# A change to a kernel

A Trainium2 kernel in raw Bass. Each change is traced through the code before it is run; then its result is given, and at the end why.

## The inputs

From the reference program:

~~~python
kernel_name = 'mk_cond_seq_d2_seqx_r4_29cc88'
~~~

The reference program's inputs, by name, type and shape:

~~~text
x: float32 [2, 1024, 288]
cond_1152: float32 [2, 288]
L0_cond_P: float32 [288, 64]
L0_cond_W: float32 [2016, 288]
L0_cond_b: float32 [2016]
L1_cond_qkv_w: float32 [288, 864]
L1_cond_qkv_b: float32 [864]
L1_cond_proj_w: float32 [288, 288]
L1_cond_proj_b: float32 [288]
L1_cond_fc1_w: float32 [288, 1152]
L1_cond_fc1_b: float32 [1152]
L1_cond_fc2_w: float32 [1152, 288]
L1_cond_fc2_b: float32 [288]
L1_cond_ada_w: float32 [288, 1728]
L1_cond_ada_b: float32 [1728]
~~~

## The kernel

This version passes the check below. Parts that the changes do not touch are left out, as marked.

~~~python
from contextlib import ExitStack
import concourse.bass as bass
from concourse import mybir
F32 = mybir.dt.float32
F16 = mybir.dt.float16
ALU = mybir.AluOpType
ACT = mybir.ActivationFunctionType
AX = mybir.AxisListType
B, T, D = 2, 1024, 288
R = 64
H, DH = 16, 18
MLP = 4 * D
P = 128
NT = B * T // P
CH = 512
NCH = B * T // CH
TPC = CH // P
BLK = ((0, 128), (128, 128), (256, 32))
NF = MLP // P
# ... lines 20 to 23 left out
FINE = 64.0
EPS = 1e-6
def build(nc, x, c, pmat, wskew, bskew, qkv_w, qkv_b, proj_w, proj_b, fc1_w, fc1_b, fc2_w, fc2_b, ada_w, ada_b, out):
    with ExitStack() as ctx:
        def sb(name, shape, dt=F32):
            return ctx.enter_context(nc.sbuf_tensor(name, shape, dt))
        def sem(name):
            return ctx.enter_context(nc.semaphore(name))
        psum = ctx.enter_context(nc.psum_tensor("psum", [P, 8, 512], F32))
        bank = [psum[:, i, :] for i in range(8)]
        X = sb("X", [P, NT, D])
# ... lines 35 to 40 stand in the diff
        o += 3 * D
        SW1 = big[:, o:o + 12 * D].rearrange("p (b n) -> p b n", b=3)
        o += 12 * D
        SCB = big[0:WROWS, o:o + 6 * D].rearrange("p (s b n) -> p s b n", s=3, b=B)
        o += 6 * D
        SB2 = big[0:1, o:o + D]
        assert o + D <= 22528 - 3 * B * T
        XT = big[:, 22528 - 3 * B * T:22528].rearrange("p (b t) -> p b t", b=3)
        stage = sb("stage", [P, 18 * D])
        SWQ = stage[:, 0:9 * D].rearrange("p (b n) -> p b n", b=3)
        SW2 = stage[:, 9 * D:18 * D].rearrange("p (b n) -> p b n", b=NF)
        CB = stage[0:WROWS, 9 * D:11 * D].rearrange("p (b n) -> p b n", b=B)
        JUNK = stage[0:WROWS, 11 * D:15 * D].rearrange("p (a n) -> p a n", a=4)
        WQ = sb("WQ", [P, 5, 3 * D], F16)
        WP = sb("WP", [P, 5, D], F16)
        W1 = sb("W1", [P, 5, MLP], F16)
        W2 = sb("W2", [P, 2, NF, D], F16)
        B2 = sb("B2", [1, 2, D], F16)
        GATE = sb("GATE", [P, 2, B, D])
        MOD = sb("MOD", [P, 4, 3, B])
        ident = sb("ident", [P, P])
        ones = sb("ones", [P, P])
        scratch = sb("scratch", [P, 9320])
        used = [0]
        def part(rows, *dims):
            n = 1
            for d in dims:
                n *= d
            a = scratch[0:rows, used[0]:used[0] + n]
            used[0] += n
            if len(dims) == 2:
                a = a.rearrange("p (a b) -> p a b", a=dims[0])
# ... lines 73 to 84 stand in the diff
        TWO = part(P, P)
        II = part(P, P)
        PS = part(P, 3, R)
        PT2 = part(P, D)
        CT = part(P, 3, B)
        SC = part(P, 3, 3, B)
        G = part(R, 2 * R)
        A = part(R, R)
        RI = part(R, R)
        SG = part(R, R)
        RHO = part(R, R)
        ROWS = part(R, 4, R)
        CG = part(R, R)
        CA = part(R, R)
        RA = part(R, R)
        DJ = part(R, 2, R)
        dg = part(R, 8)
        V2 = part(P, R)
        UP = part(R, B, R)
        NEGI = part(R, R)
        XX = part(P, 2 * R)
        YY = part(P, 2, 2 * R)
        T1 = part(P, R)
        NTs = part(P, R)
        ST = sb("ST", [P, 2, 8, NT])
        MV = sb("MV", [P, 2, NT, 2])
        BN = sb("BN", [P, 2, 6])
        FOUR = sb("FOUR", [1, P], F16)
        SELV = sb("SELV", [P, DH], F16)
# ... lines 114 to 126 stand in the diff
        assert o + 4 * CH <= 9320
        QKT = [big[:, 14336:22528].bitcast(F16).rearrange("p (w c) -> p w c", w=2),
               big[:, 0:8192].bitcast(F16).rearrange("p (w c) -> p w c", w=2)]
        VT = big[:, 8192:12288].bitcast(F16)
        E = big[:, 12288:12288 + 3 * CH].rearrange("p (a n) -> p a n", a=3)
        CST = big[:, 12288 + 3 * CH:14336].bitcast(F16)
        MASKQ, MASKK = CST[0:8, 0:CH], CST[0:9, CH:2 * CH]
        AO = stage[:, 0:NT * D].rearrange("p (b a e c d) -> p b a e c d", b=B, a=8, e=2, c=8)
        GT = [big[:, 0:NF * CH].bitcast(F16).rearrange("p (s f n) -> p s f n", s=2, f=NF),
              big[:, NF * CH:2 * NF * CH].bitcast(F16).rearrange("p (s f n) -> p s f n", s=2, f=NF)]
        G32 = big[:, 2 * NF * CH:2 * NF * CH + 2 * CH].rearrange("p (a n) -> p a n", a=2)
        YT = big[:, 2 * (NF + 1) * CH:2 * (NF + 1) * CH + 6 * D].rearrange("p (a n) -> p a n", a=6)
        vd = nc.dram_tensor("skew_entries", [B, NSKEW], F32, kind="Internal").ap()
        qkd = nc.dram_tensor("qkv_halves", [2, NCH, 3 * D, CH], F16, kind="Internal").ap()
# ... lines 141 to 149 left out
        v_sum, v_all, v_out_done, up_clear, up_in = sem("v_sum"), sem("v_all"), sem("v_out_done"), sem("up_clear"), sem("up_in")
# ... lines 151 to 155 left out
        fill_ready, fill_done = sem("fill_ready"), sem("fill_done")
# ... lines 157 to 160 left out
        delta_ready, x_rot = sem("delta_ready"), sem("x_rot")
        weights = sem("weights")
        mod_part = sem("mod_part")
        bn_s, stats, root2, scales = sem("bn_s"), sem("stats"), sem("root2"), sem("scales")
        ht_ones = sem("ht_ones")
        xn_ready, tr_ready, t32_ready, cast_done, split_done = (
            sem(n) for n in ("xn_ready", "tr_ready", "t32_ready", "cast_done", "split_done"))
        qk_ready, qk_high, qk_low = sem("qk_ready"), sem("qk_high"), sem("qk_low")
# ... lines 169 to 174 left out
        mx_ready, mx_used, mx_half = sem("mx_ready"), sem("mx_used"), sem("mx_half")
        s_ready, exp_done = sem("s_ready"), sem("exp_done")
        vg_psum, vg_ready, pv_ready, o_sum, o_norm = (sem(n) for n in ("vg_psum", "vg_ready", "pv_ready", "o_sum", "o_norm"))
        proj_ready, proj_mul, x_mid = sem("proj_ready"), sem("proj_mul"), sem("x_mid")
        fc1_ready, gelu_sb, g_high, g_low = sem("fc1_ready"), sem("gelu_sb"), sem("g_high"), sem("g_low")
# ... lines 180 to 185 stand in the diff
        EXPM = bank[6]
        MISC = bank[7]
        work = ["P'", (0, 0), (0, 1), (0, 2), (2, 0), (2, 1), (2, 2), (1, 0), (0, 3), (1, 1), (1, 2), (3, 0), (3, 1), (3, 2),
                "ada 0", "ada 1", (1, 3), "mod"]
        ADA_ROWS = ((0, 1, 3, 4), (2, 5))
        FG = len(work)
        NFILL = FG + 4
        XDONE = [work.index((i + 2, 2)) + 1 for i in range(2)]
        pieces = []
        for n, w in enumerate(work):
            pieces += [(n, p_) for p_ in range({"P'": 2, "mod": 1}.get(w, 4 if w[0] == "a" else 6 if w[1] == 3 else 4))]
        last_piece = {n: i for i, (n, _) in enumerate(pieces)}
        FIRST = 5
        PER = 2
        V_AT = 4
        V_PER = 2
        EXP_AT = 43
        NEXP = 3 + SQUARINGS
# ... lines 204 to 211 stand in the diff
        MT = [(126 * m, min(126, 3 * D - 126 * m)) for m in range(7)]
        NQ = len(MT)
        UNITS = 16 * NCH
        QSCALE = 8.0
        MROW = 16.0
        MASK = (240.0, -60000.0)
# ... lines 218 to 223 stand in the diff
            return QKT[n // 2][r:r + rows, w, 4 * u + g:4 * u + g + 64 * P - 63:64]
        block = ctx.enter_context(nc.Block())
        @block.sync
        def _(sp):
# ... lines 228 to 232 left out
            sp.dma_start(CB, c.unsqueeze(0).broadcast_to([WROWS, B, D])).then_inc(in_cb, 16)
            sp.dma_start(WL, wskew.rearrange("(p t) n -> p t n", p=WROWS)).then_inc(in_w, 16)
            for i in (0, 2, 1, 3):
                b, a = divmod(TPC * i, 8)
                sp.dma_start(X[:, TPC * i:TPC * i + TPC, :], x[b].rearrange("(p a) d -> p a d", a=8)[:, a:a + TPC, :]).then_inc(in_x[i], 16)
# ... lines 238 to 248 left out
            sp.wait_ge(v_all, 1)
# ... lines 250 to 260 left out
            def halves_out(n):
                for m, (f0, k) in enumerate(MT):
                    idx = NQ * n + m
                    sp.wait_ge(qk_low, idx + 1)
                    sp.dma_start(qkd[:, n, f0:f0 + k, :].rearrange("c f n -> f c n"), QS[0:k, idx % 4, :, :]).then_inc(qk_out[idx % 4], 16)
                for j in range(4):
                    sp.wait_ge(qk_out[j], 16 * len(range(j, NQ * (n + 1), 4)))
            def rows_in(dst, r, n, half, w, s_):
                sp.dma_start(dst[r:r + DH, :].rearrange("p (h c) -> p h c", h=H),
                             qkd[half, n, D * w:D * w + D, :].rearrange("(h d) c -> d h c", h=H)).then_inc(s_, 16)
            def qk_rows(n):
                for w, halves in ((0, (0, 1, 0)), (1, (0, 0, 1))):
                    for c_, half in enumerate(halves):
                        rows_in(QKT[n // 2][:, w, :], R * (n % 2) + DH * c_, n, half, w, qk_in[n])
            def v_rows(n):
                for half in range(2):
                    rows_in(VT, R * (n % 2) + DH * half, n, half, 2, v_in[n])
            def const_rows(n):
                r = R * (n % 2) + HALVES
                for w, k, src in ((0, 8, MASKQ), (1, 9, MASKK)):
                    sp.dma_start(QKT[n // 2][r:r + k, w, :].rearrange("p (h c) -> p h c", h=H),
                                 src.unsqueeze(1).broadcast_to([k, H, CH])).then_inc(att_rows[n // 2], 16)
# ... lines 283 to 287 left out
            sp.wait_ge(fill_done, NFILL)
# ... lines 289 to 311 left out
            for t in range(NT):
                sp.wait_ge(y_ready, t + 1)
                sp.dma_start(out[t // 8].rearrange("(p a) d -> p a d", a=8)[:, t % 8, :], YT[:, t % 6, :]).then_inc(y_out[t % 6], 16)
            for j in range(6):
                sp.wait_ge(y_out[j], 16 * len(range(j, NT, 6)))
        @block.gpsimd
        def _(pool):
            steps = [0]
            def chain(ins):
                steps[0] += 1
                ins.then_inc(pool_step, 1)
                pool.wait_ge(pool_step, steps[0])
            pool.memset(CT[:, :, :], 0.0).then_inc(ct_clear, 1)
            chain(pool.memset(ident[:, :], 0.0))
            chain(pool.memset(below[:, :], -1.0))
            chain(pool.affine_select(out=ident[:, :], in_=ident[:, :], compare_op=ALU.not_equal, fill=1.0, base=0,
                                     pattern=[[-1, P]], channel_multiplier=1))
            chain(pool.affine_select(out=below[:, :], in_=below[:, :], compare_op=ALU.is_gt, fill=0.0, base=0,
                                     pattern=[[-1, R]], channel_multiplier=1))
            chain(pool.memset(SC32[:, :, :], 0.0))
            chain(pool.memset(ones[:, :], 1.0))
            pool.tensor_copy(G[:, R:2 * R], ident[0:R, 0:R]).then_inc(consts, 1)
            pool.wait_ge(consts, 1)
            chain(pool.tensor_scalar(TWO[:, :], ident[:, :], 2.0, None, ALU.mult))
            chain(pool.tensor_scalar(NEGI[:, :], ident[0:R, 0:R], -1.0, None, ALU.mult))
            pool.memset(UP[:, :, :], 0.0).then_inc(up_clear, 1)
            for g in range(2):
                for h in range(2):
                    chain(pool.tensor_copy(II[R * g:R * g + R, R * h:R * h + R], ident[R * g:R * g + R, R * g:R * g + R]))
            pool.memset(MOD[:, :, :, :], 0.0).then_inc(consts, 1)
            pool.wait_ge(consts, 2)
            chain(pool.memset(lowrow[:, :], 0.0))
            chain(pool.memset(lowrow[64:P, :], -1.0))
            chain(pool.affine_select(out=lowrow[96:P, :], in_=lowrow[96:P, :], compare_op=ALU.not_equal, fill=0.0, base=0,
                                     pattern=[[0, 1]], channel_multiplier=1))
# ... lines 347 to 353 stand in the diff
                chain(pool.tensor_scalar(src[:, 0:2, :], src[:, 0:2, :], FINE, None, ALU.mult))
                chain(pool.tensor_copy(dst[:, 0:2, :], src[:, 0:2, :]))
                pool.tensor_tensor(dst[:, 2:4, :], src[:, 0:2, :], dst[:, 0:2, :], ALU.subtract).then_inc(weights, 1)
                r = slice(0, 98)
                chain(pool.tensor_scalar(src[r, 2, :], src[r, 2, :], FINE, None, ALU.mult))
                chain(pool.tensor_copy(dst[r, 4, :], src[r, 2, :]))
                chain(pool.tensor_scalar(dst[r, 4, :], dst[r, 4, :], lowrow[r, :], None, ALU.mult))
                pool.tensor_tensor(dst[r, 4, :], src[r, 2, :], dst[r, 4, :], ALU.add).then_inc(weights, 1)
            pool.wait_ge(in_w2, 32)
            chain(pool.tensor_scalar(SW2, SW2, FINE, None, ALU.mult))
            chain(pool.tensor_copy(W2[:, 0], SW2))
            pool.tensor_tensor(W2[:, 1], SW2, W2[:, 0], ALU.subtract).then_inc(weights, 1)
            chain(pool.tensor_scalar(SB2[:, :], SB2[:, :], FINE, None, ALU.mult))
            chain(pool.tensor_copy(B2[:, 0], SB2[:, :]))
            pool.tensor_tensor(B2[:, 1], SB2[:, :], B2[:, 0], ALU.subtract).then_inc(weights, 1)
            chain(pool.memset(MASKK, MROW))
            for dst, value, keep in ((MASKQ, MASK[0], ALU.is_equal), (MASKK[0:8], MASK[1], ALU.not_equal)):
                chain(pool.memset(dst, value))
                sel = pool.affine_select(out=dst.rearrange("p (m c) -> p m c", m=8), in_=dst.rearrange("p (m c) -> p m c", m=8),
                                         compare_op=keep, fill=0.0, base=0, pattern=[[-1, 8], [0, 64]], channel_multiplier=1)
                chain(sel) if dst is MASKQ else sel.then_inc(att_const, 1)
        @block.tensor
        def _(pe):
            pe.wait_ge(consts, 1)
            pe.wait_ge(in_p, 48)
            for b, (r0, n) in enumerate(BLK):
                mm = pe.matmul(MISC[0:R, 0:R], PS[0:n, b, :], PS[0:n, b, :], start=(b == 0), stop=(b == 2))
            mm.then_inc(gram, 1)
            def filler(n, p_):
                f = FILL[n % 2]
                if p_ == 0 and n >= 2:
                    pe.wait_ge(fill_done, n - 1)
                if work[n] == "P'":
                    for b, (r0, k) in enumerate(BLK):
                        mm = pe.matmul(f[R * p_:R * p_ + R, r0:r0 + k], PS[0:k, b, :], ident[0:k, 0:k], start=True, stop=True)
                elif work[n] == "mod":
                    pe.wait_ge(fill_done, work.index("ada 0") + 1)
                    for b, (r0, k) in enumerate(BLK):
                        mm = pe.transpose(f[0:k, P * b:P * b + P], AD[:, 0, r0:r0 + k], ident[:, :])
                elif work[n][0] == "a":
                    if p_ == 0:
# ... lines 395 to 397 left out
                    for j, v in enumerate(ADA_ROWS[int(work[n][-1])]):
                        o_, cols = f[32 * j:32 * j + 32, 0:D], slice(D * v, D * v + D)
                        if p_ < 3:
                            k = BLK[p_][1]
                            mm = pe.matmul(o_, SC32[0:k, p_, :], ADA[0:k, p_, cols], start=(p_ == 0), stop=False)
                        else:
                            mm = pe.matmul(o_, ones[0:1, 0:32], ADAB[:, cols], start=False, stop=True)
                elif work[n][1] < 3:
                    i, b = work[n]
                    if b == 0 and p_ == 0:
                        pe.wait_ge(in_x[i], 16)
                    r0, k = BLK[b]
                    mm = pe.transpose(f[0:k, P * p_:P * p_ + P], X[:, TPC * i + p_, r0:r0 + k], ident[:, :])
                else:
                    i = work[n][0]
                    if p_ == 0:
                        pe.wait_ge(fill_done, XDONE[i])
                    half, b = divmod(p_, 3)
                    r0, k = BLK[b]
                    for h in range(2):
                        c0 = CH * (i + 2 * h) + CH // 2 * half
                        mm = pe.matmul(f[R * h:R * h + R, CH // 2 * half:CH // 2 * (half + 1)], PS[0:k, b, :],
                                       XT[0:k, b, c0:c0 + CH // 2], start=(b == 0), stop=(b == 2))
                if pieces[last_piece[n]] == (n, p_):
                    mm.then_inc(fill_ready, 1)
            def gate(n):
                f = FILL[n % 2]
                pe.wait_ge(fill_done, max(n - 1, work.index("ada 1") + 1))
                g, b = divmod(n - FG, 2)
                row = 32 * g + b
                pe.matmul(f[:, 0:D], ident[0:R, row:row + 1].broadcast_to([R, P]), AD[0:R, 1, :], start=True, stop=True).then_inc(fill_ready, 1)
            def skew_matrix():
                pe.wait_ge(consts, 2)
                pe.wait_ge(up_in, 16 * (R - 1))
                for b in range(B):
                    o_ = EXPM[R * b:R * b + R, 0:R]
                    pe.matmul(o_, ident[0:R, 0:R], UP[:, b, :], start=True, stop=False)
                    mm = pe.matmul(o_, UP[:, b, :], NEGI[:, :], start=False, stop=True)
                mm.then_inc(skew_psum, 1)
            def exp_step(n):
# ... lines 438 to 441 left out
                for h in range(2):
                    cols = slice(R * h, R * h + R)
                    for b in range(B):
                        g = slice(R * b, R * b + R)
                        lhs = (XX if n < 3 else src)[g, R - R * h:2 * R - R * h]
                        mm = pe.matmul(EXPM[g, cols], lhs, src[g, cols], start=True, stop=True)
                mm.then_inc(exp_psum, 1)
            for k in range(R + LAG):
                if k < R:
# ... lines 451 to 453 left out
                    pe.matmul(PIV[k % 2][0:R, k:R + k + 1], ident[0:R, k:k + 1].broadcast_to([R, R]), G[:, k:R + k + 1],
# ... lines 455 to 458 left out
                for n, p_ in own[:1]:
                    filler(n, p_)
                j = k - LAG
                if 0 <= j < R - 1:
                    one = ident[0:R, j:j + 1].broadcast_to([R, R])
# ... lines 464 to 470 left out
                for n, p_ in own[1:]:
                    filler(n, p_)
# ... lines 473 to 477 left out
            for b in range(B):
                g = slice(R * b, R * b + R)
                mm = pe.matmul(EXPM[g, 0:R], last[g, R:2 * R], V2[g, :], start=True, stop=True)
            mm.then_inc(rot_psum, 1)
            pe.wait_ge(rot_sb, 1)
            for b in range(B):
                g = slice(R * b, R * b + R)
                mm = pe.matmul(MISC[g, 0:R], T1[g, :], V2[g, :], start=True, stop=True)
            mm.then_inc(rot_psum, 1)
            pe.wait_ge(rot_sb, 2)
            for b in range(B):
# ... lines 489 to 504 stand in the diff
                    if 3 * n + b >= 2:
                        pe.wait_ge(t32_ready, 3 * n + b - 1)
                    f = TRB[(3 * n + b) % 2]
                    for j in range(TPC):
                        rows = 96 if b == 2 else P
                        mm = pe.transpose(f[0:rows, P * j:P * j + P], XN[:, n % 2, j, r0:r0 + rows], ident[:, :])
                    mm.then_inc(tr_ready, 1)
            def qkv(n):
                pe.wait_ge(split_done, 3 * n + 3)
                if n == 0:
# ... lines 515 to 525 stand in the diff
                    turn(n + 1)
                qkv(n)
            def maxima(s_):
                n, u = divmod(s_, 16)
                if u == 0:
# ... lines 531 to 534 left out
                for g in range(4):
                    mm = pe.matmul(MXB[s_ % 2][:, P * g:P * g + P], operand(n, 0, u, g, MROWS), operand(n, 1, u, g, MROWS),
                                   start=True, stop=True)
                mm.then_inc(mx_ready, 1)
            def scores(s_):
# ... lines 540 to 544 left out
                for g in range(4):
                    mm = pe.matmul(SB[s_ % 2][:, P * g:P * g + P], operand(n, 1, u, g, MROWS + 1), operand(n, 0, u, g, MROWS + 1),
                                   start=True, stop=True)
                mm.then_inc(s_ready, 1)
            def v_groups(w):
# ... lines 550 to 555 left out
                for g in range(16):
                    mm = pe.matmul(VB[:, DH * g:DH * g + DH], VT[r:r + 2 * DH, 16 * q + g:16 * q + g + 64 * P - 63:64], SELV[r:r + 2 * DH, :],
                                   start=True, stop=True)
                mm.then_inc(vg_psum, 1)
            def values(s_):
                w, q = divmod(s_, 4)
                pe.wait_ge(exp_done, s_ + 1)
# ... lines 563 to 576 stand in the diff
                if s_ < UNITS:
# ... lines 578 to 587 stand in the diff
                    pe.wait_ge(weights, 4)
                for j in range(TPC):
                    t = TPC * (n - NCH) + j
                    if t >= 2:
                        pe.wait_ge(proj_mul, t - 1)
                    for p_, (a_, w_, r) in enumerate(PARTS):
                        mm = pe.matmul(QB[t % 2][:, 0:D], HT[0:r, n % 2, a_, P * j:P * j + P], WP[0:r, w_, :], start=(p_ == 0), stop=(p_ == 6))
                    mm.then_inc(proj_ready, 1)
# ... lines 596 to 600 left out
            def fc1(n):
                pe.wait_ge(split_done, 3 * n + 3)
                if n == 2 * NCH:
                    pe.wait_ge(weights, 6)
                for m in range(NF):
# ... lines 606 to 608 left out
                    for p_, (a_, w_, r) in enumerate(PARTS):
                        mm = pe.matmul(FB[idx % 3], W1[0:r, w_, P * m:P * m + P], HT[0:r, n % 2, a_, :], start=(p_ == 0), stop=(p_ == 6))
                    mm.then_inc(fc1_ready, 1)
            def fc2(n):
# ... lines 613 to 617 left out
                for j in range(TPC):
                    t = TPC * c_ + j
# ... lines 620 to 624 left out
                    for f in range(NF):
                        for a_, w_ in ((0, 0), (1, 0), (0, 1)):
                            mm = pe.matmul(YB[t % 2][:, 0:D], g[:, a_, f, cols], W2[:, w_, f, :], start=False, stop=(f == NF - 1 and w_ == 1))
                    mm.then_inc(fc2_ready, 1)
# ... lines 629 to 637 left out
        def _(act):
# ... lines 639 to 644 left out
            def fill_out(n):
                act.wait_ge(fill_ready, n + 1)
                f = FILL[n % 2]
                if n >= FG:
                    g, b = divmod(n - FG, 2)
                    cp = act.mul(GATE[:, g, b, :], f[:, 0:D], 1.0 / (FINE * FINE))
                elif work[n] == "P'":
                    cp = act.copy(PT2[:, :], f[:, 0:D])
                elif work[n] == "mod":
                    act.wait_ge(consts, 2)
                    fv = f[:, 0:3 * P].rearrange("p (m v b) -> p v m b", m=3, v=4)[:, :, :, 0:B]
                    for q in range(2):
                        cp = act.activation(MOD[:, q:4:2, 0:2, :], fv[:, q:4:2, 0:2, :], ACT.Copy, scale=FINE, bias=FINE * q)
                        for rep in range(3):
                            cp = act.activation(MOD[32 * rep:32 * rep + 32, q:4:2, 2, :], fv[0:32, q:4:2, 2, :], ACT.Copy, scale=FINE, bias=FINE * q)
                            if rep < 2 or q == 0:
                                cp.then_inc(mod_part, 1)
                elif work[n][0] == "a":
                    g = int(work[n][-1])
                    rows = 32 * len(ADA_ROWS[g])
                    cp = act.copy(AD[0:rows, g, :], f[0:rows, 0:D])
                else:
                    i, b = work[n]
                    if b < 3:
# ... lines 669 to 674 stand in the diff
                if k < R - 1:
                    act.wait_ge(piv_inv, k + 1)
                    act.activation(RHO[:, k:k + 1], RI[:, k:k + 1], ACT.Sqrt, scale=1.0).then_inc(rho_ready, 1)
                    act.wait_ge(rho_ready, k + 1)
                    act.wait_ge(g_new, k + 2)
# ... lines 680 to 682 left out
                for n, i in last_piece.items():
                    if FIRST + i // PER == k - 1:
                        fill_out(n)
                if k == EXP_AT:
                    act.wait_ge(skew_psum, 1)
                    for h in range(2):
# ... lines 689 to 699 stand in the diff
                    act.wait_ge(tr_ready, idx + 1)
                    if idx >= 2:
                        act.wait_ge(split_done, idx - 1)
                    rows = 96 if b == 2 else P
                    batch = (n % NCH) // 2
                    src, dst = TRB[idx % 2][0:rows, :], T32[0:rows, idx % 2, :]
                    if l == 0:
                        src = src.rearrange("p (a m v) -> p a m v", a=TPC, m=8)
                        dst = dst.rearrange("p (m a v) -> p a m v", a=TPC, m=8)
                    if l is None:
                        cp = act.mul(dst, src, FINE)
                    else:
                        cp = act.activation(dst, src, ACT.Identity,
                                            scale=MOD[0:rows, 2 * l + 1, b, batch:batch + 1], bias=MOD[0:rows, 2 * l, b, batch:batch + 1])
                    cp.then_inc(t32_ready, 1)
            def qkv_out(n):
                for m, (f0, k) in enumerate(MT):
                    idx = NQ * n + m
# ... lines 718 to 730 stand in the diff
                    act.wait_ge(pv_ready, s_ - 2)
# ... lines 732 to 750 stand in the diff
                    act.wait_ge(fc1_ready, idx + 1)
                    if idx >= 2:
                        act.wait_ge(g_low, idx - 1)
                    act.activation(G32[:, idx % 2, :], FB[idx % 3], ACT.Gelu, scale=1.0 / (FINE * FINE)).then_inc(gelu_sb, 1)
# ... lines 755 to 760 left out
        def _(dve):
# ... lines 762 to 767 left out
            def silu_cond():
                dve.wait_ge(silu_e, 1)
                dve.tensor_scalar(SC[:, 1], SC[:, 0], 1.0, None, ALU.add).then_inc(silu_e, 1)
# ... lines 771 to 773 left out
                dve.tensor_tensor(SC32[:, :, 0:B], SC[:, 2], CT[:, :, :], ALU.mult).then_inc(silu, 1)
# ... lines 775 to 779 left out
            def skew_entries(t):
# ... lines 781 to 783 left out
                for b in range(B):
                    n = B * t + b
                    if n >= 4:
                        dve.wait_ge(v_sum, n - 3)
                    dve.tensor_tensor_reduce(JUNK[:, n % 4, :], WL[:, t, :], SCB[:, 2, b, :], 1.0, 0.0, ALU.mult, ALU.add,
# ... lines 789 to 792 left out
            def exp_out(n):
                dst = YY[:, (n + 1) % 2, :]
                if n == -1:
                    dve.wait_ge(skew_ready, 2)
                    op = dve.scalar_tensor_tensor(out=dst, in0=XX[:, :], scalar=0.25, in1=II[:, :], op0=ALU.mult, op1=ALU.add)
                else:
                    dve.wait_ge(exp_psum, n + 1)
                    if n < 2:
                        op = dve.scalar_tensor_tensor(out=dst, in0=EXPM[:, 0:2 * R], scalar=1.0 / (3 - n), in1=II[:, :], op0=ALU.mult, op1=ALU.add)
                    elif n == 2:
                        op = dve.tensor_copy(dst, EXPM[:, 0:2 * R])
                    else:
                        dve.wait_ge(exp_sb, n + 1)
                        op = dve.scalar_tensor_tensor(out=dst, in0=YY[:, n % 2, :], scalar=2.0, in1=EXPM[:, 0:2 * R], op0=ALU.mult, op1=ALU.add)
# ... lines 807 to 809 left out
            for k in range(R + LAG):
# ... lines 811 to 814 left out
                if k < R - 1:
# ... lines 816 to 818 left out
                    dve.scalar_tensor_tensor(out=G[:, k + 1:R + k + 1], in0=PIV[k % 2][0:R, k + 1:R + k + 1], scalar=CG[:, k:k + 1],
                                             in1=G[:, k + 1:R + k + 1], op0=ALU.mult, op1=ALU.add).then_inc(g_new, 1)
                if 0 <= j < R - 1:
# ... lines 822 to 826 left out
                    dve.scalar_tensor_tensor(out=A[:, j + 1:R], in0=AROW[j % 2][0:R, j + 1:R], scalar=CA[:, j:j + 1],
                                             in1=A[:, j + 1:R], op0=ALU.mult, op1=ALU.add).then_inc(a_new, 1)
# ... lines 829 to 835 left out
                if k == V_AT + WTILES:
                    dve.wait_ge(v_sum, B * WTILES)
                    dve.wait_ge(in_br, 16)
                    dve.tensor_tensor(VR[:, 1], VR[:, 0], BR.unsqueeze(1).broadcast_to([WROWS, B, WTILES]), ALU.add).then_inc(v_all, 1)
# ... lines 840 to 843 left out
            for n, src in ((0, RI), (1, SG)):
                dve.tensor_tensor_reduce(DJ[:, n, :], src[:, :], ident[0:R, 0:R], 1.0, 0.0, ALU.mult, ALU.add, dg[:, n:n + 1]).then_inc(diag, 1)
# ... lines 846 to 849 left out
            dve.tensor_scalar(dg[:, 4:5], dg[:, 3:4], dg[:, 0:1], dg[:, 2:3], ALU.mult, ALU.add).then_inc(root, 1)
# ... lines 851 to 860 left out
            dve.tensor_copy(ROT[:, :], PIV[0][:, 0:D]).then_inc(rot_sb, 1)
            def stat(l, t):
                idx = NT * l + t
                if t >= 2 or l:
                    dve.wait_ge(bn_s, 2 * idx - 2)
# ... lines 866 to 888 stand in the diff
                for j in range(TPC):
                    t = TPC * (n % NCH) + j
                    if l is None:
                        dve.tensor_copy(XN[:, n % 2, j, 0:D], stage[:, D * t:D * t + D]).then_inc(xn_main, 1)
                    else:
                        dve.tensor_scalar(XN[:, n % 2, j, 0:D], X[:, t, :], MV[:, l, t, 0:1], ST[:, l, 6, t:t + 1],
                                          ALU.subtract, ALU.mult).then_inc(xn_main, 1)
                dve.wait_ge(xn_main, TPC * (n + 1))
                dve.tensor_copy(XN[:, n % 2, :, D:DX].rearrange("p t (a c) -> p t a c", a=2),
                                XN[:, n % 2, :, D - 32:D].unsqueeze(2).broadcast_to([P, TPC, 2, 32])).then_inc(xn_ready, 1)
            def split(n):
                for b in range(3):
                    idx = 3 * n + b
                    dve.wait_ge(t32_ready, idx + 1)
                    if b == 0 and n >= 2:
                        if n < NCH:
                            dve.wait_ge(qk_ready, NQ * (n - 1))
                        elif NCH + 2 <= n < 2 * NCH:
                            dve.wait_ge(proj_ready, TPC * (n - NCH - 1))
                        elif n >= 2 * NCH + 2:
                            dve.wait_ge(fc1_ready, NF * (n - 2 * NCH - 1))
                        elif n >= 2 * NCH:
                            dve.wait_ge(proj_ready, TPC * (n - NCH - 1))
                    rows = slice(0, 96) if b == 2 else slice(0, P)
                    high = HT[rows, n % 2, 4 if b == 2 else b, :]
# ... lines 914 to 916 left out
                    low = HT[rows, n % 2, 4 if b == 2 else 2 + b, :]
                    high = HT[rows, n % 2, 4 if b == 2 else b, :]
                    dve.tensor_tensor(low, T32[rows, idx % 2, :], high, ALU.subtract).then_inc(split_done, 1)
            def ones_rows(n):
# ... lines 921 to 936 stand in the diff
            split(0)
            for n in range(NCH):
                if n + 1 < NCH:
                    split(n + 1)
# ... lines 941 to 950 stand in the diff
                dve.tensor_reduce(MX[:, n, 4 * u:4 * u + 4], MXB[s_ % 2].rearrange("p (g c) -> p g c", g=4), AX.X, ALU.max,
                                  negate=True).then_inc(mx_used, 1)
                if u == 15:
                    dve.wait_ge(mx_used, s_ + 1)
# ... lines 955 to 978 stand in the diff
            split(NCH)
            for n in range(NCH, 2 * NCH):
                if n + 1 < 2 * NCH:
                    split(n + 1)
                for j in range(TPC):
                    t = TPC * (n - NCH) + j
# ... lines 985 to 987 left out
                    dve.tensor_tensor(YT[:, t % 6, :], QB[t % 2][:, 0:D], GATE[:, 0, t // 8, :], ALU.mult).then_inc(proj_mul, 1)
                    dve.wait_ge(proj_mul, t + 1)
                    dve.tensor_tensor(X[:, t, :], X[:, t, :], YT[:, t % 6, :], ALU.add).then_inc(x_mid, 1)
                    dve.wait_ge(x_mid, t + 1)
# ... lines 992 to 998 stand in the diff
            def gelu_split(n):
                c_ = n - 2 * NCH
                for m in range(NF):
                    idx = NF * c_ + m
                    dve.wait_ge(gelu_sb, idx + 1)
                    if m == 0 and c_ >= 2:
                        dve.wait_ge(fc2_ready, TPC * (c_ - 1))
                    dve.tensor_scalar(GT[c_ % 2][:, 0, m, :], G32[:, idx % 2, :], FINE, None, ALU.mult).then_inc(g_high, 1)
                    dve.wait_ge(g_high, idx + 1)
                    dve.scalar_tensor_tensor(out=GT[c_ % 2][:, 1, m, :], in0=G32[:, idx % 2, :], scalar=FINE,
                                             in1=GT[c_ % 2][:, 0, m, :], op0=ALU.mult, op1=ALU.subtract).then_inc(g_low, 1)
            def result(n):
                for j in range(TPC):
                    t = TPC * (n - 2 * NCH) + j
# ... lines 1013 to 1017 left out
                    dve.tensor_tensor(YT[:, t % 6, :], YT[:, t % 6, :], X[:, t, :], ALU.add).then_inc(y_ready, 1)
# ... lines 1019 to 1044 left out
~~~

## The check

Each version is built for the chip and then run in the instruction-level simulator with its race detector on. The run must end, and the outputs must be finite and agree with the reference within bounds. A version can fail by a data race, a semaphore race, a deadlock, NaN or inf, wrong values, a read of memory that it has not written, or a refusal by the build. The simulator fills memory that was never written with NaN and refuses most reads of bytes that still belong to an earlier tile.

## Change 1, to the kernel above

~~~diff
--- before.py
+++ after.py
@@ -35,6 +35,9 @@
         big = sb("big", [P, 22528])
         WL = big[0:WROWS, 0:WTILES * D].rearrange("p (t n) -> p t n", t=WTILES)
         o = WTILES * D
+        ZT = big[:, 0:T]
+        ROT = big[:, T:T + D]
+        AD = big[:, T + D:T + 3 * D].rearrange("p (g n) -> p g n", g=2)
         ADA = big[:, o:o + 18 * D].rearrange("p (b n) -> p b n", b=3)
         o += 18 * D
         SWP = big[:, o:o + 3 * D].rearrange("p (b n) -> p b n", b=3)
@@ -73,12 +76,9 @@
             if len(dims) == 3:
                 a = a.rearrange("p (a b c) -> p a b c", a=dims[0], b=dims[1])
             return a
-        ZT = part(P, T)
         VR = part(WROWS, 2, B, WTILES)
         BR = part(WROWS, WTILES)
         ADAB = part(1, 6 * D)
-        ROT = part(P, D)
-        AD = part(P, 2, D)
         SC32 = part(P, 3, 32)
         below = part(R, R)
         lowrow = sb("lowrow", [P, 1])
@@ -114,13 +114,14 @@
         MX = sb("MX", [P, NCH, 64])
         MR = sb("MR", [P, NCH, 64], F16)
         RD = sb("RD", [P, 2, 16])
-        VG = sb("VG", [P, 2, 16, DH + 1])
         o = 0
         DX = D + 64
         XN = scratch[:, o:o + 2 * TPC * DX].rearrange("p (a t n) -> p a t n", a=2, t=TPC)
         o += 2 * TPC * DX
         T32 = scratch[:, o:o + 2 * CH].rearrange("p (a n) -> p a n", a=2)
+        VG = scratch[:, o:o + 2 * CH].rearrange("p (a g d) -> p a g d", a=2, g=16)
         o += 2 * CH
+        OT = [scratch[:, o + a_ * 5 * CH // 2:o + a_ * 5 * CH // 2 + CH] for a_ in range(2)]
         HT = scratch[:, o:o + 5 * CH].bitcast(F16).rearrange("p (a s n) -> p a s n", a=2, s=5)
         o += 5 * CH
         QS = scratch[:, o:o + 4 * CH].bitcast(F16).rearrange("p (a s n) -> p a s n", a=4, s=2)
@@ -180,6 +181,7 @@
         fc2_ready, y_mul, y_ready = sem("fc2_ready"), sem("y_mul"), sem("y_ready")
         y_out = [sem(f"y_out{i}") for i in range(6)]
         xn_main = sem("xn_main")
+        vg_clear, ot_ready, o_turned = sem("vg_clear"), sem("ot_ready"), sem("o_turned")
         PIV = [bank[0], bank[1]]
         AROW = [bank[2], bank[5]]
         FILL = [bank[3], bank[4]]
@@ -204,8 +206,8 @@
         LAG = 2
         assert FIRST + len(pieces) // PER < R + LAG and EXP_AT + NEXP + 2 < R + LAG
         TRB = [bank[0], bank[1]]
-        QB = [bank[2], bank[3]]
-        MXB, SB, VB, PO = [bank[0], bank[1]], [bank[2], bank[3]], bank[4], [bank[5], bank[6]]
+        QB = [bank[2], bank[5], bank[6]]
+        MXB, SB, VB, PO, OB = [bank[0], bank[1]], [bank[2], bank[3]], bank[4], [bank[5], bank[6]], bank[7]
         FB = [bank[2], bank[3], bank[4]]
         YB = [bank[5], bank[6]]
         PARTS = ((0, 0, P), (1, 1, P), (2, 0, P), (3, 1, P), (0, 2, P), (1, 3, P), (4, 4, 98))
@@ -218,6 +220,7 @@
         HALVES = 3 * DH
         MROWS = HALVES + 8
         LEAD = 22
+        NORMS = [(0, TPC * n, TPC) for n in range(NCH)] + [(1, 8 * b, 8) for b in range(B)]
         BEHIND = 2
         def operand(n, w, u, g, rows):
             r = R * (n % 2)
@@ -347,7 +350,6 @@
             chain(pool.tensor_copy(SELV[:, :], ident[:, 0:DH]))
             for j in (DH, R, R + DH):
                 chain(pool.tensor_tensor(SELV[:, :], SELV[:, :], ident[:, j:j + DH], ALU.add))
-            chain(pool.memset(VG[:, :, :, DH:DH + 1], 1.0))
             chain(pool.memset(FOUR[:, :], FINE))
             for src, dst, n, s_ in ((SWQ, WQ, 3 * D, in_wq), (SWP, WP, D, in_wp), (SW1, W1, MLP, in_w1)):
                 pool.wait_ge(s_, 96)
@@ -489,16 +491,19 @@
                 g = slice(R * b, R * b + R)
                 mm = pe.matmul(PIV[0][g, 0:D], NTs[g, :], PT2[g, :], start=True, stop=True)
             mm.then_inc(rot_psum, 1)
-            for n in range(FG, NFILL):
-                gate(n)
             pe.wait_ge(rot_sb, 3)
-            pe.wait_ge(fill_done, NFILL)
-            for t in range(NT):
+            pe.wait_ge(fill_done, FG)
+            def delta(t):
                 if t >= 2:
                     pe.wait_ge(x_rot, t - 1)
                 b, a = divmod(t, 8)
                 g = slice(R * b, R * b + R)
                 pe.matmul(FILL[t % 2][:, 0:D], ZT[g, P * a:P * a + P], ROT[g, :], start=True, stop=True).then_inc(delta_ready, 1)
+            for t in range(2 * TPC):
+                delta(t)
+            pe.wait_ge(x_rot, 2 * TPC)
+            for n in range(FG, NFILL):
+                gate(n)
             def turn(n):
                 pe.wait_ge(xn_ready, n + 1)
                 for b, (r0, k) in enumerate(BLK):
@@ -515,11 +520,15 @@
                     pe.wait_ge(weights, 2)
                 for m, (f0, k) in enumerate(MT):
                     idx = NQ * n + m
-                    if idx >= 2:
-                        pe.wait_ge(qk_low, idx - 1)
+                    if idx >= 3:
+                        pe.wait_ge(qk_low, idx - 2)
                     for p_, (a_, w_, r) in enumerate(PARTS):
-                        mm = pe.matmul(QB[idx % 2][0:k, :], WQ[0:r, w_, f0:f0 + k], HT[0:r, n % 2, a_, :], start=(p_ == 0), stop=(p_ == 6))
+                        mm = pe.matmul(QB[idx % 3][0:k, :], WQ[0:r, w_, f0:f0 + k], HT[0:r, n % 2, a_, :], start=(p_ == 0), stop=(p_ == 6))
                     mm.then_inc(qk_ready, 1)
+                    if m < TPC and n + 2 < NCH:
+                        if n == 0 and m == 0:
+                            pe.wait_ge(fill_done, NFILL)
+                        delta(TPC * (n + 2) + m)
             turn(0)
             for n in range(NCH):
                 if n + 1 < NCH:
@@ -563,14 +572,21 @@
                 if q == 0:
                     pe.wait_ge(vg_ready, w + 1)
                     if w >= 2:
-                        pe.wait_ge(o_norm, w - 1)
+                        pe.wait_ge(ot_ready, w - 1)
                 for g in range(4):
-                    mm = pe.matmul(PO[w % 2][:, (DH + 1) * (4 * q + g):(DH + 1) * (4 * q + g + 1)], E[:, s_ % 3, P * g:P * g + P],
-                                   VG[:, w % 2, 4 * q + g, :], start=True, stop=True)
+                    mm = pe.matmul(PO[w % 2][32 * g:32 * g + 32, P * q:P * q + P], VG[:, w % 2, 4 * q + g, :],
+                                   E[:, s_ % 3, P * g:P * g + P], start=True, stop=True)
                 mm.then_inc(pv_ready, 1)
+            def turn_values(w):
+                pe.wait_ge(ot_ready, w + 1)
+                if w:
+                    pe.wait_ge(o_norm, w)
+                for q in range(4):
+                    mm = pe.transpose(OB[:, P * q:P * q + P], OT[w % 2][:, P * q:P * q + P], ident[:, :])
+                mm.then_inc(o_turned, 1)
             pe.wait_ge(t32_ready, 3 * NCH)
             pe.wait_ge(qk_low, NQ * NCH)
-            for s_ in range(UNITS + LEAD + BEHIND):
+            for s_ in range(UNITS + LEAD + 4):
                 st = s_ - LEAD
                 if st == -1:
                     v_groups(0)
@@ -578,10 +594,12 @@
                     maxima(s_)
                 if 0 <= st < UNITS:
                     scores(st)
-                if st >= BEHIND:
+                if 0 <= st - BEHIND < UNITS:
                     values(st - BEHIND)
                     if st % 4 == 2 and st // 4 + 1 < UNITS // 4:
                         v_groups(st // 4 + 1)
+                if st >= 7 and st % 4 == 3:
+                    turn_values(st // 4 - 1)
             def project(n):
                 pe.wait_ge(split_done, 3 * n + 3)
                 if n == NCH:
@@ -669,6 +687,7 @@
                         k = BLK[b][1]
                         cp = act.copy(XT[0:k, b, CH * i:CH * i + CH], f[0:k, :])
                     else:
+                        act.wait_ge(v_all, 1)
                         cp = act.copy(ZT[:, CH * i:CH * i + CH], f[:, :])
                 cp.then_inc(fill_done, 1)
             for k in range(R + LAG + 1):
@@ -689,11 +708,10 @@
                         act.mul(XX[:, R * h:R * h + R], EXPM[:, 0:R], (1 - 2 * h) * 2.0 ** -SQUARINGS).then_inc(skew_ready, 1)
             act.wait_ge(diag, 2)
             act.activation(dg[:, 2:3], dg[:, 0:1], ACT.Sqrt, scale=1.0).then_inc(root, 1)
-            for n in range(FG, NFILL):
-                fill_out(n)
-            def norm_root(l):
-                act.wait_ge(stats, l + 1)
-                act.activation(ST[:, l, 1, :], ST[:, l, 0, :], ACT.Sqrt).then_inc(root2, 1)
+            def norm_root(q):
+                l, t0, k = NORMS[q]
+                act.wait_ge(stats, q + 1)
+                act.activation(ST[:, l, 1, t0:t0 + k], ST[:, l, 0, t0:t0 + k], ACT.Sqrt).then_inc(root2, 1)
             def turn_out(n, l):
                 for b in range(3):
                     idx = 3 * n + b
@@ -718,13 +736,18 @@
                     act.wait_ge(qk_ready, idx + 1)
                     if idx >= 4:
                         act.wait_ge(qk_out[idx % 4], 16 * (idx // 4))
-                    act.mul(QS[0:k, idx % 4, 0, :], QB[idx % 2][0:k, :], QSCALE / (FINE * FINE)).then_inc(qk_high, 1)
+                    act.mul(QS[0:k, idx % 4, 0, :], QB[idx % 3][0:k, :], QSCALE / (FINE * FINE)).then_inc(qk_high, 1)
             norm_root(0)
+            norm_root(1)
+            for n in range(FG, NFILL):
+                fill_out(n)
             turn_out(0, 0)
             for n in range(NCH):
                 if n + 1 < NCH:
                     turn_out(n + 1, 0)
                 qkv_out(n)
+                if n + 2 < NCH:
+                    norm_root(n + 2)
             def exponentials(s_):
                 act.wait_ge(s_ready, s_ + 1)
                 if s_ >= 3:
@@ -732,19 +755,30 @@
                 act.activation(E[:, s_ % 3, :], SB[s_ % 2], ACT.Exp, scale=DH ** -0.5 / (QSCALE * QSCALE)).then_inc(exp_done, 1)
             def v_out(w):
                 act.wait_ge(vg_psum, w + 1)
+                if w == 0:
+                    act.wait_ge(vg_clear, 2)
                 if w >= 2:
                     act.wait_ge(pv_ready, 4 * w - 4)
                 act.mul(VG[:, w % 2, :, 0:DH], VB[:, 0:16 * DH].rearrange("p (g d) -> p g d", g=16), 1.0 / QSCALE).then_inc(vg_ready, 1)
+            def values_out(w):
+                act.wait_ge(pv_ready, 4 * w + 4)
+                if w >= 2:
+                    act.wait_ge(o_turned, w - 1)
+                act.copy(OT[w % 2], PO[w % 2]).then_inc(ot_ready, 1)
             v_out(0)
-            for st in range(UNITS):
-                exponentials(st)
+            for st in range(UNITS + 4):
+                if st < UNITS:
+                    exponentials(st)
                 if st >= BEHIND and st % 4 == 2 and st // 4 + 1 < UNITS // 4:
                     v_out(st // 4 + 1)
+                if st >= 6 and st % 4 == 2:
+                    values_out((st - 6) // 4)
             turn_out(NCH, None)
             for n in range(NCH, 2 * NCH):
                 if n + 1 < 2 * NCH:
                     turn_out(n + 1, None)
-            norm_root(1)
+            norm_root(NCH)
+            norm_root(NCH + 1)
             def gelu(n):
                 for m in range(NF):
                     idx = NF * (n - 2 * NCH) + m
@@ -866,23 +900,23 @@
                 dve.bn_stats(BN[:, t % 2, :], X[:, t, :]).then_inc(bn_s, 1)
                 dve.wait_ge(bn_s, 2 * idx + 1)
                 dve.bn_aggr(MV[:, l, t, :], BN[:, t % 2, :]).then_inc(bn_s, 1)
-            def norm_scales(l):
-                s_ = ST[:, l]
-                n0 = 5 * l
-                dve.wait_ge(bn_s, 2 * NT * (l + 1))
-                dve.tensor_scalar(s_[:, 0, :], MV[:, l, :, 1], EPS, None, ALU.add).then_inc(stats, 1)
-                dve.wait_ge(root2, l + 1)
-                dve.wait_ge(stats, l + 1)
+            def norm_scales(q):
+                l, t0, k = NORMS[q]
+                s_ = ST[:, l, :, t0:t0 + k]
+                dve.wait_ge(bn_s, 2 * (NT * l + t0 + k))
+                dve.tensor_scalar(s_[:, 0, :], MV[:, l, t0:t0 + k, 1], EPS, None, ALU.add).then_inc(stats, 1)
+                dve.wait_ge(root2, q + 1)
+                dve.wait_ge(stats, q + 1)
                 dve.reciprocal(s_[:, 2, :], s_[:, 1, :]).then_inc(scales, 1)
-                dve.wait_ge(scales, n0 + 1)
+                dve.wait_ge(scales, 5 * q + 1)
                 dve.tensor_tensor(s_[:, 3, :], s_[:, 2, :], s_[:, 2, :], ALU.mult).then_inc(scales, 1)
-                dve.wait_ge(scales, n0 + 2)
+                dve.wait_ge(scales, 5 * q + 2)
                 dve.tensor_tensor(s_[:, 4, :], s_[:, 3, :], s_[:, 0, :], ALU.mult).then_inc(scales, 1)
-                dve.wait_ge(scales, n0 + 3)
+                dve.wait_ge(scales, 5 * q + 3)
                 dve.tensor_scalar(s_[:, 5, :], s_[:, 4, :], -0.5, 1.5, ALU.mult, ALU.add).then_inc(scales, 1)
-                dve.wait_ge(scales, n0 + 4)
+                dve.wait_ge(scales, 5 * q + 4)
                 dve.tensor_tensor(s_[:, 6, :], s_[:, 5, :], s_[:, 2, :], ALU.mult).then_inc(scales, 1)
-                dve.wait_ge(scales, n0 + 5)
+                dve.wait_ge(scales, 5 * q + 5)
             def source(n, l):
                 if n >= 2:
                     dve.wait_ge(tr_ready, 3 * n - 3)
@@ -921,16 +955,21 @@
                 for a_ in range(2):
                     dve.memset(HT[96:P, a_, 4, :], FINE).then_inc(ht_ones, 1)
                 dve.wait_ge(ht_ones, 2 * n + 2)
-            for t in range(NT):
+            def rotated(t):
                 dve.wait_ge(delta_ready, t + 1)
                 dve.tensor_tensor(X[:, t, :], FILL[t % 2][:, 0:D], X[:, t, :], ALU.add).then_inc(x_rot, 1)
                 if t >= 1:
                     dve.wait_ge(x_rot, t)
-                    stat(0, t - 1)
-            dve.wait_ge(x_rot, NT)
-            stat(0, NT - 1)
-            norm_scales(0)
-            dve.wait_ge(fill_done, NFILL)
+                    if t % TPC:
+                        stat(0, t - 1)
+                if t % TPC == TPC - 1:
+                    dve.wait_ge(x_rot, t + 1)
+                    stat(0, t)
+            for t in range(2 * TPC):
+                rotated(t)
+                if t % TPC == TPC - 1:
+                    norm_scales(t // TPC)
+            dve.wait_ge(fill_done, FG)
             ones_rows(0)
             source(0, 0)
             source(1, 0)
@@ -941,10 +980,17 @@
                 for m, (f0, k) in enumerate(MT):
                     idx = NQ * n + m
                     dve.wait_ge(qk_high, idx + 1)
-                    dve.scalar_tensor_tensor(out=QS[0:k, idx % 4, 1, :], in0=QB[idx % 2][0:k, :], scalar=QSCALE / (FINE * FINE),
+                    dve.scalar_tensor_tensor(out=QS[0:k, idx % 4, 1, :], in0=QB[idx % 3][0:k, :], scalar=QSCALE / (FINE * FINE),
                                              in1=QS[0:k, idx % 4, 0, :], op0=ALU.mult, op1=ALU.subtract).then_inc(qk_low, 1)
+                    if m < TPC and n + 2 < NCH:
+                        rotated(TPC * (n + 2) + m)
                 if n + 2 < NCH:
+                    norm_scales(n + 2)
                     source(n + 2, 0)
+            dve.wait_ge(split_done, 3 * NCH)
+            dve.memset(VG[:, :, :, :], 0.0).then_inc(vg_clear, 1)
+            dve.wait_ge(vg_clear, 1)
+            dve.memset(VG[:, :, :, DH:DH + 1], 1.0).then_inc(vg_clear, 1)
             def maximum(s_):
                 n, u = divmod(s_, 16)
                 dve.wait_ge(mx_ready, s_ + 1)
@@ -955,24 +1001,24 @@
                     dve.tensor_scalar(MR[:, n, :], MX[:, n, :], 1.0 / MROW, None, ALU.mult).then_inc(mx_half, 1)
             def normalise(w):
                 n, q = divmod(w, 4)
-                dve.wait_ge(pv_ready, 4 * w + 4)
+                dve.wait_ge(o_turned, w + 1)
                 if w == 0:
                     dve.wait_ge(weights, 8)
                 if w >= 2:
                     dve.wait_ge(o_norm, w - 1)
-                po = PO[w % 2][:, 0:16 * (DH + 1)].rearrange("p (g d) -> p g d", g=16)
+                po = OB.rearrange("p (g d) -> p g d", g=16)
                 dve.reciprocal(RD[:, w % 2, :], po[:, :, DH]).then_inc(o_sum, 1)
                 dve.wait_ge(o_sum, w + 1)
                 dve.tensor_tensor(AO[:, n // 2, :, :, 4 * (n % 2) + q, :],
                                   po[:, :, 0:DH].rearrange("p (a e) d -> p a e d", e=2),
                                   RD[:, w % 2, :].rearrange("p (a e) -> p a e", e=2).unsqueeze(3).broadcast_to([P, 8, 2, DH]),
                                   ALU.mult).then_inc(o_norm, 1)
-            for s_ in range(UNITS + LEAD + BEHIND):
+            for s_ in range(UNITS + LEAD + 5):
                 if s_ < UNITS:
                     maximum(s_)
-                k = s_ - LEAD - BEHIND - 3
-                if k >= 0 and k % 4 == 0:
-                    normalise(k // 4)
+                st = s_ - LEAD
+                if st >= 8 and st % 4 == 0:
+                    normalise(st // 4 - 2)
             dve.wait_ge(o_norm, UNITS // 4)
             source(NCH, None)
             source(NCH + 1, None)
@@ -992,7 +1038,8 @@
                     stat(1, t)
                 if n + 2 < 2 * NCH:
                     source(n + 2, None)
-            norm_scales(1)
+            norm_scales(NCH)
+            norm_scales(NCH + 1)
             source(2 * NCH, 1)
             source(2 * NCH + 1, 1)
             split(2 * NCH)
~~~

### Trace

1. Hunks in order.
 - `ZT`, `ROT`, `AD` move from `scratch` parts to `big[:, 0:1888]`, under `WL`.
 - Their `part` calls go, so later parts shift down.
 - `VG` loses its own tensor and aliases `T32` as [P,2,16,32]; `OT` aliases `HT`.
 - Semaphores `vg_clear`, `ot_ready`, `o_turned` are added.
 - `QB` becomes banks 2, 5, 6; `OB` is bank 7; `NORMS` has 6 entries.
 - Pool loses the `VG` ones memset.
 - PE: `delta` is split 8 early and 8 inside `qkv`; gates move after the first 8; `values` is transposed; `turn_values` is new.
 - ACT: a `v_all` wait before `ZT`, `norm_root(q)`, `values_out`.
 - DVE: `norm_scales(q)`, `rotated`, `VG` clears, `normalise` from `OB`.

2. Size of `WL`. There are 64*63/2 = 2016 skew entries over at most 128 rows, so `WTILES` is at least 16. The assert `o + D <= 16384` with 40*288 = 11520 columns beside it allows at most 16. Hence `WL` is 126 rows by 4608 columns. Columns 0:1888 lie inside it and end before `ADA` at 4608.

3. Does ACT overwrite `WL` while DVE reads it? The first `ZT` write is fill (0,3), index 8, behind `act.wait_ge(v_all, 1)`. `v_all` follows `dve.wait_ge(v_sum, B * WTILES)`, so every `WL` read is complete. The `AD` copies (indices 14, 15) come later on ACT. `ROT` is written by DVE itself, after the loop. Can that wait hang? The last piece of index 8 is number 35, so ACT meets it at k = 5+17+1 = 23; DVE emits `v_all` at k = 20. No cycle.

4. Who overwrites `ZT` before its last read? `QKT[1]` is `big[:, 0:8192]`, filled by SP for n = 2, 3. `delta(8..15)` now run during `qkv(0)` and `qkv(1)`, and read rows 64:128 (b = 1). `qk_rows(2)` and `(3)` need halves stored after `qk_low` of chunks 2 and 3, later than all deltas. `const_rows(2)` writes rows 54 to 62, outside the late reads; `const_rows(3)` writes rows 118 to 126 across all columns, inside them. The printed guard is `sp.wait_ge(fill_done, NFILL)`, which is met before `delta(8)`. Where `const_rows(3)` is called lies in lines 289 to 311, left out. This remains an open risk, not a finding. `AD` is safe: the gates reading it precede fill_done 22.

5. Prologue order. PE waits fill_done 18, then deltas 0..7 on banks 3/4. DVE `rotated(0..3)`: t=1 does stat 0, t=2 stat 1, t=3 stats 2 and 3; t=4 skips the repeat. `norm_scales(0)` waits bn_s 8, sends stats 1; ACT `norm_root(0)` answers root2 1. The second set runs likewise to bn_s 16 and scales 10. PE waits x_rot 8, then gates 18..21; gate 20 waits fill_done 19. ACT serves them after `norm_root(1)`. No cycle.

6. `qkv` interleave. n=0, m=0: matmul into bank 2, wait fill_done 22, then `delta(8)` with x_rot 7. DVE emits qk_low 1, then `rotated(8)`. At m=3 PE needs qk_low 1 for bank 2 reuse. In general idx-2 is the count for idx-3, the right one for three banks. `norm_scales(2)` comes after m=6 and ACT `norm_root(2)` after `qkv_out(0)`. `source(2,0)` then lets `turn(2)` go. n=1 does tiles 12..15; n=2, 3 do none. The counts agree.

7. New banks. Bank 5 was `AROW[1]`, bank 6 `EXPM`. `qkv(0)` follows split_done 3, which rests on DVE work after rot_sb 3 and ACT work after all fills. Both earlier uses are over. At attention, banks 3/4 become `SB[1]` and `VB`; PE waits qk_low 28, behind DVE's last `rotated`. `project` on banks 2 and 5 starts after split(NCH), itself after every o_norm. FC1 and FC2 follow all x_mid through the norm. No collision is visible.

8. Shifted parts against `XN`, `T32`, `HT`. The DVE wait falls from NFILL to FG before `ones_rows(0)`. The gates read `AD` in `big` and the separate `ident`, so no scratch part is live through them. PE's last reads of `PT2` and `NTs` precede rot_psum 3, awaited by DVE.

9. `VG` over `T32`. `dve.wait_ge(split_done, 3 * NCH)` ends the T32 reads, the memset 0 is awaited before the ones column, and ACT waits vg_clear 2. v_out writes 0:18, so all 32 columns are defined: 18 values, one, 13 zeros. The later `turn_out(NCH, None)` follows tr_ready of a transpose that is after o_norm 16. Ordered.

10. `values` operands. Output is [32,128] at partitions 32g, columns 128q; K = 128, M = 32, N = 128. Base 96 is already a quadrant used by the ada groups. Each is a start/stop singleton, so clearing written-bits harms nothing, as the Trainium skill's PSUM page describes bits cleared without touching data. All 128x512 of `PO` is written before pv_ready 4w+4.

11. `OT` and `OB`. `OT[a]` covers `HT` slots s=0 and 1 of half a, sparing the constant rows in s=4; split later rewrites both slots in full. The HT readers in `qkv(3)` precede pv_ready on PE, and the skill's TensorE page says matmuls complete in program order. The transpose gives OB[p, 128q+32g+d], so `(g d)` with g=16 indexes 4q+g and d=18 is the sum. Correct layout.

12. Attention trips. Unit group 0: values at st 2..5, `values_out(0)` at ACT st 6, `turn_values(0)` at PE st 7, `normalise(0)` at DVE st 8. At st 11 PE needs o_norm 1; DVE has maximum(30) before normalise(0), so maxima(31), (32) proceed. `values(8)` at st 10 waits ot_ready 1. Last: values(63) at st 65, values_out(15) at 66, turn_values(15) at 67, normalise(15) at 68; the loops end at 67, 67 and 68. Reuse: OT needs o_turned w-1, OB needs o_norm w. Complete.

13. Final norms: entries 4 and 5 wait bn_s 48 and 64, root2 5 and 6, scales to 30. ACT answers in order. Fine.

14. Weighing: no certain fault follows from the printed lines. The riskiest access is `delta(8..15)` reading `ZT` under `QKT[1]`; the qk_low waits in `halves_out` close it for `qk_rows`, while the place of `const_rows(3)` is unseen. The forecast is a pass, with a data race as the alternative.

Verdict before the run: it passes the check (chance of passing: 70 in 100).

### Result

The version passed the check.

## Why change 1 passed

A near version failed with a data race:

~~~text
RaceCondition: Single-core race (core 0)
WRITE(scratch) without proper synchronization with prior op READ(scratch) which is PE instruction #459, but this WRITE is only synchronized with PE instructions through #455.
Prior Instruction I-1274 :  PE Matmult wait:S[fill_done]>=20 out=[dt.float32@psum_set+2048:[[4096, 128], [1, 288]]] in=[dt.float32@scratch_set+2096:[[9320, 64], [1, 288]], dt.float32@ident_set+33:[[128, 64], [0, 128]]] start_tensor_calc=True stop_tensor_calc=True tile_size=(64, 128) tile_position=(0, 0)  update:S[fill_ready]++1
[cut]
~~~

From that version to this one:

~~~diff
--- before.py
+++ after.py
@@ -38,4 +38,5 @@
         ZT = big[:, 0:T]
         ROT = big[:, T:T + D]
+        AD = big[:, T + D:T + 3 * D].rearrange("p (g n) -> p g n", g=2)
         ADA = big[:, o:o + 18 * D].rearrange("p (b n) -> p b n", b=3)
         o += 18 * D
@@ -79,5 +80,4 @@
         BR = part(WROWS, WTILES)
         ADAB = part(1, 6 * D)
-        AD = part(P, 2, D)
         SC32 = part(P, 3, 32)
         below = part(R, R)
~~~

The easiest place to break is the lowered wait `dve.wait_ge(fill_done, FG)`. It lets DVE start `source(0, 0)` and `source(1, 0)`, which write `XN` in `scratch[0:2816]`, once 18 fills are done, while PE may still be running the four gates. Each gate reads `AD[0:R, 1, :]`. The line that keeps this right is `AD = big[:, T + D:T + 3 * D]`, which puts `AD` outside `scratch`.

In the near version `AD = part(P, 2, D)` followed `VR` (64), `BR` (16) and `ADAB` (1728). So `AD` began at 1808 and its second half at 2096, the message's `scratch_set+2096`. The named read, with `S[fill_done]>=20`, is gate 21, since max(20, 16) = 20. The writer is not printed. Likely it is DVE's `source(1, 0)`, whose j = 2 row covers 2112:2400. Instruction 455 is likely `delta(7)`, and 456 to 459 the four gates.

The rule comes from the message: a write must be ordered after the earlier read of the same bytes. In `big`, the next writers fill `QKT[1]`. The SP's `sp.wait_ge(fill_done, NFILL)` is printed, but the calls after it are left out.

The trace in hindsight. The forecast was right. Step 8 decided it: it saw the wait fall from NFILL to FG and that "The gates read `AD` in `big`", which is exactly where the near version raced. One detail in step 4 is loose: `const_rows(3)` writes row 126 only for `w` = 1, so over `ZT` and `ROT` it writes rows 118 to 125; the doubt itself was fair. Steps 2 and 4 rested on left-out lines (the sizes behind `WL`, the call of `const_rows(3)`), and so in part did step 8 (DVE's wait on `rot_psum`) and step 12 (the waits in `maxima`). The pass settles step 4's open doubt for the simulator: `const_rows(3)` does not race with `delta(8)` to `delta(15)`. It settles nothing about the chip.

To carry over. When a wait is lowered so that a buffer's new owner may start earlier, list every read or write still in flight past the new count that no other wait covers, and check that none of its operands aliases that buffer, by adding up the offsets.
